# A change to a kernel

A Trainium2 kernel in Tile for eight cores. Each change is traced through the code before it is run; then its result is given, and at the end why.

## The inputs

From the reference program:

~~~python
kernel_name = 'mk_adj_resnorm_d1_adj_r2_11efc2'
_drawn_inputs = setup_float32
def setup_float32(seed: int=0):
    np.random.seed(seed)
    _w = jnp.asarray
    def _rec_inputs():
        import jax
        import jax.numpy as jnp
        _gk = jax.random.key(0)
        x = -0.0005207 + 1.001 * jax.random.normal(jax.random.fold_in(_gk, 1), (4096, 256), jnp.float32)
        _w = (1.0 + jnp.arange(4096, dtype=jnp.float32)) ** (-0.5)
        _w = _w / _w.mean()
        _pij = jnp.clip(0.00195312 * _w[:, None] * _w[None, :], 0.0, 1.0)
        _a = jax.random.uniform(jax.random.fold_in(_gk, 2), (4096, 4096)) < _pij
        _af = _a.astype(jnp.float32)
        adj = _af
        return (x, adj)
    x, adj = _rec_inputs()
    def _L0_gnn_setup():
        import jax, jax.numpy as jnp
        import numpy as np
        N = 2048
        INPUT_DIM = 256
        KEY_DIM = 64
        OUT_DIM = 256
        N_HEADS = 8
        def _xavier_normal(key, shape, gain):
            fan_in, fan_out = (shape[-2], shape[-1])
            std = gain * (2.0 / (fan_in + fan_out)) ** 0.5
            return jax.random.normal(key, shape, dtype=jnp.float32) * std
        key = jax.random.key(0)
        kx, ka, kk, kq, kv, ko = jax.random.split(key, 6)
        gain = 2.0 ** 0.5
        node_matrix = jax.random.normal(kx, (N, INPUT_DIM), dtype=jnp.float32)
        adjacency_matrix = jax.random.randint(ka, (N, N), 0, 2).astype(jnp.float32)
        Wks = _xavier_normal(kk, (N_HEADS, INPUT_DIM, KEY_DIM), gain)
        Wqs = _xavier_normal(kq, (N_HEADS, INPUT_DIM, KEY_DIM), gain)
        Wvs = _xavier_normal(kv, (N_HEADS, INPUT_DIM, KEY_DIM), gain)
        Wo = _xavier_normal(ko, (N_HEADS, KEY_DIM, OUT_DIM), gain)
        return {'node_matrix': node_matrix, 'adjacency_matrix': adjacency_matrix, 'Wks': Wks, 'Wqs': Wqs, 'Wvs': Wvs, 'Wo': Wo}
    _L0_gnn_all = _L0_gnn_setup()
    _L0_gnn_in = {k: v for k, v in _L0_gnn_all.items() if k in ('Wks', 'Wqs', 'Wvs', 'Wo')}
    del _L0_gnn_all
    return {'x': x, 'adj': adj, 'L0_gnn_Wks': _L0_gnn_in['Wks'], 'L0_gnn_Wqs': _L0_gnn_in['Wqs'], 'L0_gnn_Wvs': _L0_gnn_in['Wvs'], 'L0_gnn_Wo': _L0_gnn_in['Wo']}
def setup_float32(seed=0):
    import zlib
    import numpy as np
    out = dict(_drawn_inputs(seed))
    spreads = {}
    factors = {}
    for name, (base, spread) in spreads.items():
        noise = np.random.default_rng([zlib.crc32(name.encode()), seed]).standard_normal(out[name].shape)
        drawn = base * np.exp(spread * noise) if base else spread * noise
        out[name] = jnp.asarray(drawn.astype(out[name].dtype))
    for name, factor in factors.items():
        out[name] = (out[name] * factor).astype(out[name].dtype)
    return out
def setup_inputs():
    return {k: jnp.asarray(v).astype(jnp.bfloat16) for k, v in setup_float32(0).items()}
~~~

## The kernel

This version passes the check below. Parts that the changes do not touch are left out, as marked.

~~~python
import ml_dtypes
import numpy as np
import concourse.bass as bass
from concourse import mybir
dt = mybir.dt
ALU = mybir.AluOpType
ACTF = mybir.ActivationFunctionType
AX = mybir.AxisListType
BF, F32, I32, U32 = dt.bfloat16, dt.float32, dt.int32, dt.uint32
BIG = 1.0e16
BLOCKS = ((0, 512, 48), (512, 1024, 40), (1536, 1024, 32), (2560, 1024, 24), (3584, 512, 16))
NCAND = sum(b[2] for b in BLOCKS)
# ... lines 13 to 26 left out
def constants():
# ... lines 28 to 30 left out
    perm = np.zeros((128, 4, 512), np.float32)
    perm[n % 128, n // 128, 16 * g + k] = 1
    ind = np.zeros((128, 4, 32), np.float32)
    ind[n % 128, n // 128, g] = 2.0 ** (k + 8)
    p = np.arange(128)
    sel = np.zeros((128, 4, 2, 8, 16), np.float32)
    for t in range(4):
        for lq in range(8):
            for kk in range(16):
                sel[p % 32 == 8 * t + lq, t, kk // 8, lq, kk] = 1
    msk = np.zeros((128, 4, 32), np.float32)
    msk[p, p // 32, :] = 1
    rep = np.zeros((128, 8, 8, 16), np.float32)
    for h in range(8):
        rep[p, p // 16, h, p % 16] = -BIG
    ident = np.eye(128, dtype=np.float32)
    bits = np.zeros((128, NCAND + 5), np.int32)
    o = 0
    for start, _, cap in BLOCKS:
        bits[:, o : o + cap] = 0x40000000 | start // 512
        o += cap
    bits[:, :NCAND] |= (p // 32 << 3)[:, None]
    bits[:, NCAND] = 1 << (p % 8)
    q = 16 * g + k
    bits[q % 128, NCAND + 1 + q // 128] = n
    iota = np.arange(256, dtype=np.float32)[None, :].astype(bf)
    first = np.concatenate([ind.reshape(128, -1), ident], 1).astype(bf)
    rest = np.concatenate([a.reshape(128, -1) for a in (perm, sel, msk, rep)], 1).astype(bf)
    return first, rest, np.ascontiguousarray(bits), iota
def kernel(tc, ins, outs):
    nc = tc.nc
    x, adj = ins["x"], ins["adj"]
    wk, wq, wv, wo = (ins["L0_gnn_" + n] for n in ("Wks", "Wqs", "Wvs", "Wo"))
    out = outs[0]
    pid = nc.partition_id()
    c_first, c_rest, c_bits, c_iota = constants()
    d_first = nc.inline_tensor(c_first, name="c_first")
    d_rest = nc.inline_tensor(c_rest, name="c_rest")
    d_bits = nc.inline_tensor(c_bits, name="c_bits")
    d_iota = nc.inline_tensor(c_iota, name="c_iota")
    adj_n = adj[:, :].rearrange("(u p r) m -> r p u m", u=4, r=8)
    x_n = x[:, :].rearrange("(u p r) d -> r p u d", u=4, r=8)
    out_n = out[:, :].rearrange("(n r) d -> n (r d)", r=8)
    with tc.sbuf_pool(name="per", bufs=1) as per:
        first = per.tile([128, 256], BF, name="first")
        rest = per.tile([128, c_rest.shape[1]], BF, name="rest")
        bits = per.tile([128, NCAND + 5], I32, name="bits")
        iota = per.tile([128, 256], BF, name="iota")
        ones = per.tile([128, 32], BF, name="ones")
        eps = per.tile([128, 1], F32, name="eps")
        A = [per.tile([128, 4, cols], BF, name=f"A{b}") for b, (_, cols, _) in enumerate(BLOCKS)]
        xn = per.tile([128, 4, 256], BF, name="xn")
        xq = per.tile([128, 4, 256], BF, name="xq")
        GT = per.tile([128, 2, 32, 128], BF, name="GT")
        YT = per.tile([128, 2, 8, 512], BF, name="YT")
        wq_s = per.tile([128, 2, 8, 64], BF, name="wq_s")
        wk_s = per.tile([128, 2, 8, 64], BF, name="wk_s")
        wv_s = per.tile([128, 2, 8, 64], BF, name="wv_s")
        wo_s = per.tile([128, 4, 256], BF, name="wo_s")
        nc.vector.memset(ones[:], 1.0)
        nc.vector.memset(iota[:], 0.0)
        nc.vector.memset(eps[:], 1e-5)
        nc.scalar.dma_start(out=first[:], in_=d_first[:, :])
        nc.scalar.preload_act_table_set("natural_log_exp_and_others")
        nc.scalar.dma_start(out=iota[0:1, :], in_=d_iota[:, :])
        for b, (start, cols, _) in enumerate(BLOCKS):
            nc.sync.dma_start(out=A[b][:], in_=adj_n[bass.ds(pid, 1), :, :, start : start + cols])
            if b == 1:
                nc.sync.dma_start(out=bits[:], in_=d_bits[:, :])
        nc.sync.dma_start(out=xn[:], in_=x_n[bass.ds(pid, 1), :, :, :])
        nc.sync.dma_start(out=rest[:, 0:2048], in_=d_rest[:, 0:2048])
        for w, ws in ((wq, wq_s), (wk, wk_s)):
            for c in range(2):
                nc.sync.dma_start(out=ws[:, c, :, :], in_=w[:, c * 128 : (c + 1) * 128, :].rearrange("h d k -> d h k"))
        nc.sync.dma_start(out=rest[:, 2048:], in_=d_rest[:, 2048:])
        for c in range(2):
            nc.sync.dma_start(out=wv_s[:, c, :, :], in_=wv[:, c * 128 : (c + 1) * 128, :].rearrange("h d k -> d h k"))
        nc.sync.dma_start(out=wo_s[:], in_=wo[:, :, :].rearrange("(a b) k o -> (b k) a o", b=2))
        ind = first[:, 0:128].rearrange("p (u l) -> p u l", u=4)
        ident = first[:, 128:256]
        perm = rest[:, 0:2048].rearrange("p (u q) -> p u q", u=4)
        sel = rest[:, 2048:3072].rearrange("p (t h f) -> p t h f", t=4, h=2)
        msk = rest[:, 3072:3200].rearrange("p (s r) -> p s r", s=4)
        rep = rest[:, 3200:4224].rearrange("p (l f) -> p l f", l=8)
        bit = bits[:, NCAND : NCAND + 1]
# ... lines 116 to 162 stand in the diff
    idxS = fs.tile([128, 16], U32, name="idxS")
    B4 = fs.tile([128, 4, 192], BF, name="B4")
    B0 = fs.tile([128, 512], BF, name="B0")
    cand = fs.tile([128, NCAND], F32, name="cand")
    ki = fs.tile([128, NCAND], I32, name="ki")
# ... lines 168 to 175 stand in the diff
                v = A[b][:, u, lo - start : hi - start].rearrange("p (n r) -> p n r", r=8)[:, :, bass.ds(pid, 1)]
                d = slice((lo - 1024 * u) // 8, (hi - 1024 * u) // 8)
                if b == 0:
                    nc.vector.tensor_tensor(out=v, in0=v, in1=ident[:, d].unsqueeze(2), op=ALU.max)
# ... lines 180 to 185 stand in the diff
        io = iota.rearrange("p (e a) -> p e a", e=8)[:, :, 0 : n // 8]
        for s in range(4):
            nc.tensor.matmul(pw[32 * s : 32 * s + 32, 0:n], lhsT=ones, rhs=io, start=True, stop=False, tile_position=(0, 32 * s))
            for u in range(4):
                nc.tensor.matmul(pw[32 * s : 32 * s + 32, 0:n], lhsT=ind[:, u, :], rhs=av[:, u, s, :, :], start=False, stop=u == 3, tile_position=(0, 32 * s))
        key = fs.tile([128, 256], F32, name="key", bufs=2)
        src = pw
        for r in range(cap // 8):
            m8 = cand[:, o + 8 * r : o + 8 * r + 8]
            nc.vector.max(out=m8, in_=src[:, 0:n])
            if r < cap // 8 - 1:
# ... lines 197 to 203 stand in the diff
    sp = fs.tile([32, 64], I32, name="sp")
    k2f, srtf, spf = k2[:].bitcast(F32), srt[:].bitcast(F32), sp[:].bitcast(F32)
    def merge(lo, hi):
        for r in range(lo, hi):
            nc.vector.max(out=srtf[:, 8 * r : 8 * r + 8], in_=k2f)
            if r < 15:
                nc.vector.match_replace(out=k2f, in_to_replace=srtf[:, 8 * r : 8 * r + 8], in_values=k2f, imm_value=0.0)
    merge(0, 4)
    nodes(nc, fs, srt[:, 0:32], 128, 32, "m", idxM[:, 0:1, :])
    merge(4, 9)
    c3 = fs.tile([32, 4, 40], F32, name="c3")
    for s in range(4):
        (nc.scalar.copy if s % 2 else nc.vector.tensor_copy)(c3[:, s, :], srtf[32 * s : 32 * s + 32, 32:72])
    c3v = c3[:].rearrange("p s r -> p (s r)")
    for q in range(8):
        nc.vector.max(out=spf[:, 8 * q : 8 * q + 8], in_=c3v)
        if q < 7:
            nc.vector.match_replace(out=c3v, in_to_replace=spf[:, 8 * q : 8 * q + 8], in_values=c3v, imm_value=0.0)
    st = fs.tile([32, 2, 32], U32, name="st")
    nodes(nc, fs, sp[:], 32, 64, "s", st[:])
    stv = st[:].rearrange("p a (x y) -> p a x y", y=2)
# ... lines 225 to 231 stand in the diff
        return t
    pairs = [4, 5, 6, 7, 0, 1, 2, 3, 8, 9, 10, 11, 12, 13, 14, 15]
    members = {pr: [2 * pr, 2 * pr + 1] if pr else [1] for pr in pairs}
    xm, xs = {}, {}
    def main_rows(prs):
        for pr in prs:
            for l in members[pr]:
                xm[l] = gather(idxM[:, 0, l : l + 1], "xm", 31)
# ... lines 240 to 253 stand in the diff
    xqT = fs.tile([128, 2, 512], BF, name="xqT")
    QT = fs.tile([128, 4, 512], BF, name="QT")
    for c in range(2):
        pt = pp.tile([128, 4, 128], BF, name="pt2", tag="b")
        for a in range(4):
            nc.tensor.transpose(pt[:, a, :], wk_s[:, c, 2 * a : 2 * a + 2, :].rearrange("p a b -> p (a b)"), ident)
        nc.scalar.copy(wkT[:, :, c, :], pt[:])
    for t in (1, 0, 2, 3):
        ts = slice(128 * t, 128 * t + 128)
        pt = pp.tile([128, 256], F32, name="pxq", tag="b")
        for u in range(4):
            nc.tensor.matmul(pt[:], lhsT=perm[:, u, ts], rhs=xn[:, u, :], start=u == 0, stop=u == 3)
        nc.scalar.copy(xq[:, t, :], pt[:])
        pt = pp.tile([128, 2, 128], BF, name="pxt", tag="b")
        for c in range(2):
            nc.tensor.transpose(pt[:, c, :], xq[:, t, 128 * c : 128 * c + 128], ident)
        nc.scalar.copy(xqT[:, :, ts], pt[:])
        pq = pp.tile([128, 4, 128], F32, name="pq", tag="b")
        for a in range(4):
            for c in range(2):
                nc.tensor.matmul(pq[:, a, :], lhsT=wq_s[:, c, 2 * a : 2 * a + 2, :].rearrange("p a b -> p (a b)"), rhs=xqT[:, c, ts], start=c == 0, stop=c == 1)
        nc.scalar.mul(QT[:, :, ts], pq[:], 0.125)
        for c in range(2):
            for par in range(2):
                pg = pp.tile([128, 4, 128], F32, name="pg", tag="d")
                for i in range(4):
# ... lines 280 to 346 stand in the diff
        o = 0
        for b, (_, _, cap) in enumerate(BLOCKS):
            o += cap
            nc.vector.tensor_scalar(ovf[:, b : b + 1], cand[:, o - 1 : o], 256.0, None, ALU.is_ge)
        lim = float(np.array([0x40000000 | 1 << 13], np.int32).view(np.float32)[0])
        nc.vector.tensor_scalar(ovf[:, 5:6], srtf[:, 127:128], lim, None, ALU.is_ge)
        nc.vector.tensor_scalar(ovf[:, 6:7], srtf[:, SEG : SEG + 1], lim, None, ALU.is_ge)
        nc.vector.memset(ovf[:, 7:8], 0.0)
        nc.vector.tensor_scalar(ovf[0:32, 7:8], spf[:, 63:64], lim, None, ALU.is_ge)
        for s in range(4):
            nc.vector.memset(ovf[32 * s : 32 * s + 1, 6:8], 0.0)
# ... lines 358 to 423 stand in the diff
    t2 = pool.tile([p, n], I32, name="t2" + tag)
    t3 = pool.tile([p, n], I32, name="t3" + tag)
    nc.vector.tensor_scalar(t1[:], keys, 7, 9, ALU.bitwise_and, ALU.logical_shift_left)
    nc.vector.tensor_scalar(t2[:], keys, 10, 7, ALU.logical_shift_right, ALU.bitwise_and)
    nc.vector.scalar_tensor_tensor(t3[:], keys, 0x3F8, t2[:], ALU.bitwise_and, ALU.bitwise_or)
    nc.vector.tensor_tensor(out=t1[:], in0=t1[:], in1=t3[:], op=ALU.add)
    nc.vector.transpose(out=dst.rearrange("p a l -> p (a l)"), in_=t1[:].bitcast(U32))
def spread(nc, pool, keys, p, n, sel, msk, dst, tag, ts=(0, 1, 2, 3)):
    wb = pool.tile([p, 2, n], I32, name="wb" + tag, bufs=2)
    nc.vector.tensor_scalar(wb[:, 0, :], keys, 13, 255, ALU.logical_shift_right, ALU.bitwise_and)
    nc.vector.tensor_scalar(wb[:, 1, :], keys, 21, 255, ALU.logical_shift_right, ALU.bitwise_and)
    if msk is None:
        w = pool.tile([p, 2, n], BF, name="w" + tag)
        nc.vector.tensor_copy(out=w[:], in_=wb[:])
    else:
        w = pool.tile([p, 2, 4 * n], BF, name="w" + tag, bufs=2)
        for i in range(2):
            nc.vector.tensor_tensor(
                out=w[:, i, :].rearrange("p (s r) -> p s r", s=4),
                in0=wb[:, i, :].unsqueeze(1).to_broadcast([p, 4, n]),
                in1=msk,
                op=ALU.mult,
            )
    for j, t in enumerate(ts):
        for i in range(2):
            nc.tensor.matmul(dst[:, j, :], lhsT=sel[0:p, t, i, :], rhs=w[:, i, :], start=i == 0, stop=i == 1)
def unset(nc, pool, src, bit, dst, shape, tag):
    a = pool.tile(shape, I32, name="ua" + tag)
    nc.scalar.copy(a[:], src)
    nc.vector.tensor_scalar(a[:], a[:], bit, None, ALU.bitwise_and)
    nc.vector.tensor_scalar(dst, a[:], 0.0, None, ALU.is_equal)
def dense(tc, x, A, GT, YT, perm, ident):
    nc = tc.nc
    with tc.sbuf_pool(name="dn", bufs=1) as dn, tc.psum_pool(name="dnp", bufs=2) as pp:
        X = dn.tile([128, 32, 256], BF, name="X")
        XT = dn.tile([128, 2, 4096], BF, name="dXT")
        nc.sync.dma_start(out=X[:], in_=x[:, :].rearrange("(c p) d -> p c d", p=128))
        for a in A:
            nc.vector.tensor_scalar(a[:], a[:], -1.0, None, ALU.add)
        for half in range(2):
            for b in range(8):
                pt = pp.tile([128, 4, 128], BF, name="dpt")
                for i in range(4):
                    nc.tensor.transpose(pt[:, i, :], X[:, 4 * b + i, half * 128 : half * 128 + 128], ident)
                nc.vector.tensor_copy(out=XT[:, half, 512 * b : 512 * b + 512], in_=pt[:].rearrange("p a b -> p (a b)"))
        S = dn.tile([128, 4096], F32, name="dS")
        P = dn.tile([128, 4096], BF, name="dP")
        PT = dn.tile([128, 32, 128], BF, name="dPT")
        R = dn.tile([128, 4, 8, 16], BF, name="dR")
        mx8 = dn.tile([128, 8], F32, name="mx8")
        nm = dn.tile([128, 1], F32, name="dnm")
        sm = dn.tile([128, 1], F32, name="dsm")
        with tc.For_i(0, 32, 1) as l:
            sl = perm.rearrange("p u (l k) -> p u l k", k=16)[:, :, bass.ds(l, 1), :]
            for u in range(4):
                nc.vector.tensor_scalar(R[:, u, :, :], sl[:, u, :, :].to_broadcast([128, 8, 16]), BIG, None, ALU.mult)
            for b in range(8):
                a, o = next((A[i], 512 * b - s) for i, (s, w, _) in enumerate(BLOCKS) if s <= 512 * b < s + w)
                ps = pp.tile([128, 512], F32, name="dps")
                for c in range(2):
                    nc.tensor.matmul(ps[:], lhsT=GT[:, c, bass.ds(l, 1), :].rearrange("p a f -> p (a f)"), rhs=XT[:, c, 512 * b : 512 * b + 512], start=c == 0, stop=False)
                for u in range(4):
                    nc.tensor.matmul(ps[:], lhsT=R[:, u, :, :].rearrange("p h k -> p (h k)"), rhs=a[:, u, o : o + 512], start=False, stop=u == 3)
                nc.scalar.copy(S[:, 512 * b : 512 * b + 512], ps[:])
                nc.vector.reduce_max(out=mx8[:, b : b + 1], in_=ps[:], axis=AX.X)
            nc.vector.tensor_reduce(out=nm[:], in_=mx8[:], axis=AX.X, op=ALU.max, negate=True)
            nc.scalar.activation(P[:], S[:], ACTF.Exp, bias=nm[:], accum_out=sm[:])
            nc.vector.reciprocal(sm[:], sm[:])
            nc.vector.tensor_scalar(P[:], P[:], sm[:], None, ALU.mult)
            for b in range(8):
                pt = pp.tile([128, 4, 128], BF, name="dpt")
                for i in range(4):
                    nc.tensor.transpose(pt[:, i, :], P[:, (4 * b + i) * 128 : (4 * b + i + 1) * 128], ident)
                nc.vector.tensor_copy(out=PT[:, 4 * b : 4 * b + 4, :], in_=pt[:])
            py = pp.tile([128, 2, 128], F32, name="dpy")
            for c in range(2):
                for b in range(32):
                    nc.tensor.matmul(py[:, c, :], lhsT=X[:, b, c * 128 : c * 128 + 128], rhs=PT[:, b, :], start=b == 0, stop=b == 31)
            for c in range(2):
                nc.vector.tensor_copy(
                    out=YT[:, c, :, :].rearrange("p h (l k) -> p h l k", k=16)[:, :, bass.ds(l, 1), :],
                    in_=py[:, c, :].rearrange("p (h l k) -> p h l k", l=1, k=16),
                )
~~~

## The check

Each version is built for the chip and then run in the instruction-level simulator with its race detector on. The run must end, and the outputs must be finite and agree with the reference within bounds. A version can fail by a data race, a semaphore race, a deadlock, NaN or inf, wrong values, a read of memory that it has not written, or a refusal by the build. The simulator fills memory that was never written with NaN and refuses most reads of bytes that still belong to an earlier tile. Tile gives a tile its slot at its first write; tiles of one tag take their slots in the order in which the code first writes them, while other ready work may be reordered; a deadlock over slots is found when the kernel is built.

## Change 1, to the kernel above

~~~diff
--- before.py
+++ after.py
@@ -116,47 +116,63 @@
         rows = bits[:, NCAND + 1 :].bitcast(U32)
         every = [per.tile([128, 8, 256], BF, name=f"every{t}") for t in range(4)]
         flags = per.tile([128, 8, 16], BF, name="flags")
-        def tail(t, sb, pp, cc, recv):
-            pz = pp.tile([128, 4, 128], F32, name="pz", tag="d")
-            for a in range(4):
-                for b in range(2):
-                    for c in range(2):
-                        nc.tensor.matmul(pz[64 * b : 64 * b + 64, a, :], lhsT=wv_s[:, c, 2 * a + b, :], rhs=YT[:, c, 2 * a + b, 128 * t : 128 * t + 128], start=c == 0, stop=c == 1)
-            ZT = sb.tile([128, 4, 128], BF, name="ZT", bufs=2)
-            nc.scalar.copy(ZT[:], pz[:])
-            po = pp.tile([128, 256], F32, name="po", tag="b")
-            nc.tensor.matmul(po[:], lhsT=ident, rhs=xq[:, t, :], start=True, stop=False)
-            for a in range(4):
-                nc.tensor.matmul(po[:], lhsT=ZT[:, a, :], rhs=wo_s[:, a, :], start=False, stop=a == 3)
-            st = sb.tile([128, 6], F32, name="bst", bufs=2)
-            mv = sb.tile([128, 2], F32, name="mv", bufs=2)
-            rs = sb.tile([128, 2], F32, name="rs", bufs=2)
-            mine = sb.tile([128, 256], BF, name="mine", bufs=4)
-            nc.vector.bn_stats(out=st[:], in_=po[:])
-            nc.vector.bn_aggr(out=mv[:], in_=st[:])
-            nc.scalar.activation(rs[:, 0:1], mv[:, 1:2], ACTF.Ln, bias=eps[:])
-            nc.scalar.activation(rs[:, 1:2], rs[:, 0:1], ACTF.Exp, scale=-0.5)
-            nc.vector.tensor_scalar(mine[:], po[:], mv[:, 0:1], rs[:, 1:2], ALU.subtract, ALU.mult)
-            cc.remote_dma_broadcast_einops(every[t][:], mine[:], remote_sem=recv, repeat="R p f -> S p R f")
-            cc.wait_inc(recv, 16, acquire=[every[t][:]])
+        class Tail:
+            def __init__(self, t, sb, pp):
+                self.t, self.sb, self.pp = t, sb, pp
+            def heads(self):
+                t = self.t
+                self.pz = self.pp.tile([128, 4, 128], F32, name="pz", tag="e", bufs=1)
+                for a in range(4):
+                    for b in range(2):
+                        for c in range(2):
+                            nc.tensor.matmul(self.pz[64 * b : 64 * b + 64, a, :], lhsT=wv_s[:, c, 2 * a + b, :], rhs=YT[:, c, 2 * a + b, 128 * t : 128 * t + 128], start=c == 0, stop=c == 1)
+            def heads_out(self):
+                self.ZT = self.sb.tile([128, 4, 128], BF, name="ZT", bufs=2)
+                nc.scalar.copy(self.ZT[:], self.pz[:])
+            def outputs(self):
+                self.po = self.pp.tile([128, 256], F32, name="po", tag="e", bufs=1)
+                nc.tensor.matmul(self.po[:], lhsT=ident, rhs=xq[:, self.t, :], start=True, stop=False)
+                for a in range(4):
+                    nc.tensor.matmul(self.po[:], lhsT=self.ZT[:, a, :], rhs=wo_s[:, a, :], start=False, stop=a == 3)
+            def moments(self):
+                st = self.sb.tile([128, 6], F32, name="bst", bufs=2)
+                self.mv = self.sb.tile([128, 2], F32, name="mv", bufs=2)
+                nc.vector.bn_stats(out=st[:], in_=self.po[:])
+                nc.vector.bn_aggr(out=self.mv[:], in_=st[:])
+            def norm(self):
+                rs = self.sb.tile([128, 2], F32, name="rs", bufs=2)
+                self.mine = self.sb.tile([128, 256], BF, name="mine", bufs=4)
+                nc.scalar.activation(rs[:, 0:1], self.mv[:, 1:2], ACTF.Ln, bias=eps[:])
+                nc.scalar.activation(rs[:, 1:2], rs[:, 0:1], ACTF.Exp, scale=-0.5)
+                nc.vector.tensor_scalar(self.mine[:], self.po[:], self.mv[:, 0:1], rs[:, 1:2], ALU.subtract, ALU.mult)
+        def send(t, mine, cc):
+            cc.remote_dma_broadcast_einops(every[t][:], mine[:], remote_sem=cc.sems[t], repeat="R p f -> S p R f")
+            cc.wait_inc(cc.sems[t], 16, acquire=[every[t][:]])
+        stores = []
         def store(t):
-            nc.gpsimd.indirect_dma_start(
+            one = nc.gpsimd.indirect_dma_start(
                 out=out_n, out_offset=bass.IndirectOffsetOnAxis(ap=rows[:, t : t + 1], axis=0), in_=every[t][:].rearrange("p r d -> p (r d)"), in_offset=None
             )
+            for other in stores:
+                tc.declare_no_dep(one.ins, other, reason="the tiles hold different rows")
+            stores.append(one.ins)
         group = [list(range(8))]
         with tc.sbuf_pool(name="fast", bufs=1) as fs, tc.psum_pool(name="fastp", bufs=2) as pp:
             with tc.collective(replica_groups=group, shared_outs=[flags[:]] + [e[:] for e in every], sems=5) as cc:
-              with tc.manual_schedule(engines={mybir.EngineType.Pool}):
-                full = attention(tc, x, pid, A, xn, xq, GT, YT, wq_s, wk_s, ind, ident, iota, ones, perm, sel, msk, rep, bit, bits, flags, fs, pp, cc, tail, store)
+                full = attention(tc, x, pid, A, xn, xq, GT, YT, wq_s, wk_s, ind, ident, iota, ones, perm, sel, msk, rep, bit, bits, flags, fs, pp, cc, Tail, send, store)
         with tc.If(full > 0):
             dense(tc, x, A, GT, YT, perm, ident)
             with tc.sbuf_pool(name="again", bufs=1) as sb, tc.psum_pool(name="againp", bufs=2) as pp:
                 with tc.collective(replica_groups=group, shared_outs=[e[:] for e in every], sems=4) as cc:
                     for t in range(4):
-                        tail(t, sb, pp, cc, cc.sems[t])
+                        tl = Tail(t, sb, pp)
+                        for stage in (tl.heads, tl.heads_out, tl.outputs, tl.moments, tl.norm):
+                            stage()
+                        send(t, tl.mine, cc)
+                stores.clear()
                 for t in range(4):
                     store(t)
-def attention(tc, x, pid, A, xn, xq, GT, YT, wq_s, wk_s, ind, ident, iota, ones, perm, sel, msk, rep, bit, bits, flags, fs, pp, cc, tail, store):
+def attention(tc, x, pid, A, xn, xq, GT, YT, wq_s, wk_s, ind, ident, iota, ones, perm, sel, msk, rep, bit, bits, flags, fs, pp, cc, Tail, send, store):
     nc = tc.nc
     ovf = fs.tile([128, 8], F32, name="ovf")
     idxM = fs.tile([128, 4, 32], U32, name="idxM")
@@ -168,8 +184,10 @@
     k2 = fs.tile([128, NCAND], I32, name="k2")
     nid = fs.tile([128, 128], BF, name="nid")
     nc.vector.tensor_scalar(nid[:], ident, -1.0, 1.0, ALU.mult, ALU.add)
-    o = 0
-    for b, (start, cols, cap) in enumerate(BLOCKS):
+    PSs = [fs.tile([128, 2, 128], BF, name=f"PS{i}") for i in range(4)]
+    for t in PSs:
+        nc.vector.memset(t[:], 0.0)
+    for b, (start, cols, _) in enumerate(BLOCKS):
         for u in range(4):
             lo, hi = max(start, 1024 * u), min(start + cols, 1024 * u + 1024)
             if lo < hi:
@@ -180,6 +198,8 @@
                 else:
                     nc.gpsimd.tensor_tensor(out=v, in0=v, in1=nid[:, d].unsqueeze(2), op=ALU.mult)
                     nc.gpsimd.tensor_tensor(out=v, in0=v, in1=ident[:, d].unsqueeze(2), op=ALU.add)
+    o = 0
+    for b, (start, cols, cap) in enumerate(BLOCKS):
         n = cols // 4
         pw = pp.tile([128, 256], F32, name="pw", tag="a")
         av = A[b][:].rearrange("p u (a s e) -> p u s e a", s=4, e=8)
@@ -197,7 +217,7 @@
                 nc.vector.match_replace(out=key[:, 0:n], in_to_replace=m8, in_values=src[:, 0:n], imm_value=-1.0)
                 src = key
         sl = slice(o, o + cap)
-        (nc.gpsimd if b < 4 else nc.vector).tensor_copy(out=ki[:, sl], in_=cand[:, sl])
+        (nc.scalar.copy if b < 4 else nc.vector.tensor_copy)(ki[:, sl], cand[:, sl])
         nc.vector.scalar_tensor_tensor(k2[:, sl], ki[:, sl], 5, bits[:, sl], ALU.logical_shift_left, ALU.bitwise_or)
         o += cap
     srt = fs.tile([128, 128], I32, name="srt")
@@ -225,7 +245,7 @@
     for par in range(2):
         for hi in range(2):
             d = 64 * par + 32 * hi
-            nc.vector.tensor_copy(out=idxS[d : d + 32, :], in_=stv[:, hi, :, par])
+            spilled = nc.vector.tensor_copy(out=idxS[d : d + 32, :], in_=stv[:, hi, :, par])
     def gather(idx, name, bufs):
         t = fs.tile([128, 256], BF, name=name, bufs=bufs)
         nc.gpsimd.indirect_dma_start(out=t[:], out_offset=None, in_=x[:, :], in_offset=bass.IndirectOffsetOnAxis(ap=idx, axis=0))
@@ -240,14 +260,111 @@
     def spill_rows(prs):
         for pr in prs:
             xs[pr] = gather(idxS[:, pr : pr + 1], "xs", 16)
-    main_rows(pairs[0:6])
-    spill_rows(pairs[0:4])
-    main_rows(pairs[6:8])
-    spill_rows(pairs[4:8])
-    pb = pp.tile([128, 4, 128], F32, name="pb", tag="c")
+    class Pair:
+        def __init__(self, pr):
+            self.pr, self.gs = pr, members[pr]
+            self.g0 = self.gs[0] % 2
+        def rows(self):
+            self.pt = pp.tile([128, 2, 3, 128], BF, name="ptx", tag="a")
+            for c in range(2):
+                for l in self.gs:
+                    nc.tensor.transpose(self.pt[:, c, 2 * (l % 2), :], xm[l][:, c * 128 : c * 128 + 128], ident)
+                nc.tensor.transpose(self.pt[:, c, 1, :], xs[self.pr][:, c * 128 : c * 128 + 128], ident)
+        def rows_out(self):
+            self.XT = fs.tile([128, 2, 3, 128], BF, name="XT", bufs=3)
+            nc.scalar.copy(self.XT[:, :, self.g0 : 3, :], self.pt[:, :, self.g0 : 3, :])
+        def scores(self):
+            XTv = self.XT[:].rearrange("p c b r -> p c (b r)").rearrange("p c (g r) -> p c g r", g=2)
+            self.ps = ps = pp.tile([128, 2, 192], F32, name="ps", tag="b")
+            for l in self.gs:
+                i = l % 2
+                nc.tensor.matmul(ps[:, i, :], lhsT=GT[:, 0, l, :], rhs=XTv[:, 0, i, :], start=True, stop=False)
+                m, q = (64, 0) if i else (0, 128)
+                nc.tensor.matmul(ps[:, i, m : m + 128], lhsT=rep[:, l % 8, :], rhs=B4[:, l // 8, 0:128], start=False, stop=False, skip_group_check=True)
+                nc.tensor.matmul(ps[:, i, q : q + 64], lhsT=rep[:, l % 8, :], rhs=B4[:, l // 8, 128:192], start=False, stop=False, skip_group_check=True)
+                nc.tensor.matmul(ps[:, i, :], lhsT=GT[:, 1, l, :], rhs=XTv[:, 1, i, :], start=False, stop=True)
+        def top(self):
+            self.nm = fs.tile([128, 2], F32, name="nm", bufs=3)
+            nc.vector.tensor_reduce(out=self.nm[:, self.g0 : 2], in_=self.ps[:, self.g0 : 2, :], axis=AX.X, op=ALU.max, negate=True)
+        def exps(self):
+            self.P = fs.tile([128, 2, 192], BF, name="P", bufs=3)
+            self.sm = fs.tile([128, 2], F32, name="sm", bufs=3)
+            for l in self.gs:
+                i = l % 2
+                nc.scalar.activation(self.P[:, i, :], self.ps[:, i, :], ACTF.Exp, bias=self.nm[:, i : i + 1], accum_out=self.sm[:, i : i + 1])
+        def scale(self):
+            P, sm, g0 = self.P, self.sm, self.g0
+            if g0:
+                nc.vector.memset(P[:, 0, 128:192], 0.0)
+            nc.vector.reciprocal(sm[:, g0:2], sm[:, g0:2])
+            for l in self.gs:
+                i = l % 2
+                nc.vector.tensor_scalar(P[:, i, :], P[:, i, :], sm[:, i : i + 1], None, ALU.mult)
+        def turn(self):
+            self.pt = pp.tile([128, 3, 128], BF, name="ptp", tag="c", bufs=1)
+            Pv = self.P[:].rearrange("p g r -> p (g r)")
+            for i in range(self.g0, 3):
+                nc.tensor.transpose(self.pt[:, i, :], Pv[:, 128 * i : 128 * i + 128], ident)
+        def turn_out(self):
+            self.PT = fs.tile([128, 2, 128], BF, name="PT", bufs=3)
+            self.PS = PSs[self.pr % 4]
+            nc.vector.tensor_copy(out=self.PT[:, self.g0 : 2, :], in_=self.pt[:, 2 * self.g0 : 3 : 2, :])
+            for l in self.gs:
+                i = l % 2
+                nc.vector.tensor_copy(out=self.PS[64 * i : 64 * i + 64, i, :], in_=self.pt[64 * i : 64 * i + 64, 1, :])
+        def sums(self):
+            self.py = pp.tile([128, 2, 2, 128], F32, name="py", tag="d")
+            for l in self.gs:
+                i = l % 2
+                for c in range(2):
+                    nc.tensor.matmul(self.py[:, i, c, :], lhsT=xm[l][:, c * 128 : c * 128 + 128], rhs=self.PT[:, i, :], start=True, stop=False)
+                    nc.tensor.matmul(self.py[:, i, c, :], lhsT=xs[self.pr][:, c * 128 : c * 128 + 128], rhs=self.PS[:, i, :], start=False, stop=True)
+        def sums_out(self):
+            dst = YT[:, :, :, 32 * self.pr + 16 * self.g0 : 32 * self.pr + 32].rearrange("p c h (g k) -> p (c h) g k", k=16)
+            src = self.py[:, self.g0 : 2, :, :].rearrange("p g c (h k) -> p (c h) g k", k=16)
+            (nc.vector.tensor_copy if self.pr % 2 else nc.scalar.copy)(dst, src)
+    class Heavy:
+        def rows(self):
+            self.pt = pp.tile([128, 2, 512], BF, name="ptx0", tag="a")
+            for c in range(2):
+                for i in range(4):
+                    nc.tensor.transpose(self.pt[:, c, 128 * i : 128 * i + 128], xg[i][:, c * 128 : c * 128 + 128], ident)
+        def rows_out(self):
+            self.XT = fs.tile([128, 2, 512], BF, name="XT0")
+            nc.scalar.copy(self.XT[:], self.pt[:])
+        def scores(self):
+            self.ps = pp.tile([128, 512], F32, name="ps0", tag="b")
+            for c in range(2):
+                nc.tensor.matmul(self.ps[:], lhsT=GT[:, c, 0, :], rhs=self.XT[:, c, :], start=c == 0, stop=False)
+            nc.tensor.matmul(self.ps[:], lhsT=rep[:, 0, :], rhs=B0[:], start=False, stop=True)
+        def top(self):
+            self.nm = fs.tile([128, 1], F32, name="nm0")
+            nc.vector.tensor_reduce(out=self.nm[:], in_=self.ps[:], axis=AX.X, op=ALU.max, negate=True)
+        def exps(self):
+            self.sm = fs.tile([128, 1], F32, name="sm0")
+            self.P = fs.tile([128, 512], BF, name="P0")
+            nc.scalar.activation(self.P[:], self.ps[:], ACTF.Exp, bias=self.nm[:], accum_out=self.sm[:])
+        def scale(self):
+            nc.vector.reciprocal(self.sm[:], self.sm[:])
+            nc.vector.tensor_scalar(self.P[:], self.P[:], self.sm[:], None, ALU.mult)
+        def turn(self):
+            self.pt = pp.tile([128, 4, 128], BF, name="ptp0", tag="c", bufs=1)
+            for i in range(4):
+                nc.tensor.transpose(self.pt[:, i, :], self.P[:, 128 * i : 128 * i + 128], ident)
+        def turn_out(self):
+            self.PT = fs.tile([128, 4, 128], BF, name="PT0")
+            nc.vector.tensor_copy(out=self.PT[:], in_=self.pt[:])
+        def sums(self):
+            self.py = pp.tile([128, 2, 128], F32, name="py0", tag="d")
+            for c in range(2):
+                for i in range(4):
+                    nc.tensor.matmul(self.py[:, c, :], lhsT=xg[i][:, c * 128 : c * 128 + 128], rhs=self.PT[:, i, :], start=i == 0, stop=i == 3)
+        def sums_out(self):
+            nc.scalar.copy(YT[:, :, :, 0:16].rearrange("p c h k -> p (c h) k"), self.py[:].rearrange("p c (h k) -> p (c h) k", k=16))
+    pb = pp.tile([128, 4, 128], F32, name="pb", tag="c", bufs=1)
     spread(nc, fs, srt[:, 0:32], 128, 32, sel, msk, pb, "m")
     unset(nc, fs, pb[:], bit, B4[:, :, 0:128], [128, 4, 128], "m")
-    pb = pp.tile([128, 4, 64], F32, name="pb2", tag="c")
+    pb = pp.tile([128, 4, 64], F32, name="pb2", tag="c", bufs=1)
     spread(nc, fs, sp[:], 32, 64, sel, None, pb, "s")
     unset(nc, fs, pb[:], bit, B4[:, :, 128:192], [128, 4, 64], "s")
     wkT = fs.tile([128, 4, 2, 128], BF, name="wkT")
@@ -280,67 +397,12 @@
                     nc.tensor.matmul(pg[:, i, :], lhsT=wkT[64 * par : 64 * par + 64, i, c, :], rhs=QT[64 * par : 64 * par + 64, i, ts], start=True, stop=True)
                 dst = GT[:, c, 8 * t : 8 * t + 8, :].rearrange("p l (i b k) -> p b l i k", b=2, k=16)[:, par]
                 nc.scalar.copy(dst, pg[:].rearrange("p i (l k) -> p l i k", k=16))
-    PSs = [fs.tile([128, 2, 128], BF, name=f"PS{i}") for i in range(4)]
-    for t in PSs:
-        nc.gpsimd.memset(t[:], 0.0)
-    def pair(pr):
-        gs = members[pr]
-        pt = pp.tile([128, 2, 3, 128], BF, name="ptx", tag="a")
-        for c in range(2):
-            for l in gs:
-                nc.tensor.transpose(pt[:, c, 2 * (l % 2), :], xm[l][:, c * 128 : c * 128 + 128], ident)
-            nc.tensor.transpose(pt[:, c, 1, :], xs[pr][:, c * 128 : c * 128 + 128], ident)
-        g0 = gs[0] % 2
-        XT = fs.tile([128, 2, 3, 128], BF, name="XT", bufs=3)
-        nc.scalar.copy(XT[:, :, g0:3, :], pt[:, :, g0:3, :])
-        XTv = XT[:].rearrange("p c b r -> p c (b r)").rearrange("p c (g r) -> p c g r", g=2)
-        ps = pp.tile([128, 2, 192], F32, name="ps", tag="b")
-        for l in gs:
-            i = l % 2
-            nc.tensor.matmul(ps[:, i, :], lhsT=GT[:, 0, l, :], rhs=XTv[:, 0, i, :], start=True, stop=False)
-            m, q = (64, 0) if i else (0, 128)
-            nc.tensor.matmul(ps[:, i, m : m + 128], lhsT=rep[:, l % 8, :], rhs=B4[:, l // 8, 0:128], start=False, stop=False, skip_group_check=True)
-            nc.tensor.matmul(ps[:, i, q : q + 64], lhsT=rep[:, l % 8, :], rhs=B4[:, l // 8, 128:192], start=False, stop=False, skip_group_check=True)
-            nc.tensor.matmul(ps[:, i, :], lhsT=GT[:, 1, l, :], rhs=XTv[:, 1, i, :], start=False, stop=True)
-        nm = fs.tile([128, 2], F32, name="nm", bufs=3)
-        nc.vector.tensor_reduce(out=nm[:, g0:2], in_=ps[:, g0:2, :], axis=AX.X, op=ALU.max, negate=True)
-        P = fs.tile([128, 2, 192], BF, name="P", bufs=3)
-        if g0:
-            nc.vector.memset(P[:, 0, 128:192], 0.0)
-        sm = fs.tile([128, 2], F32, name="sm", bufs=3)
-        for l in gs:
-            i = l % 2
-            nc.scalar.activation(P[:, i, :], ps[:, i, :], ACTF.Exp, bias=nm[:, i : i + 1], accum_out=sm[:, i : i + 1])
-        nc.vector.reciprocal(sm[:, g0:2], sm[:, g0:2])
-        for l in gs:
-            i = l % 2
-            nc.vector.tensor_scalar(P[:, i, :], P[:, i, :], sm[:, i : i + 1], None, ALU.mult)
-        pt = pp.tile([128, 3, 128], BF, name="ptp", tag="c")
-        PT = fs.tile([128, 2, 128], BF, name="PT", bufs=3)
-        PS = PSs[pr % 4]
-        Pv = P[:].rearrange("p g r -> p (g r)")
-        for i in range(3):
-            if i or not g0:
-                nc.tensor.transpose(pt[:, i, :], Pv[:, 128 * i : 128 * i + 128], ident)
-        nc.vector.tensor_copy(out=PT[:, g0:2, :], in_=pt[:, 2 * g0 : 3 : 2, :])
-        for l in gs:
-            i = l % 2
-            nc.vector.tensor_copy(out=PS[64 * i : 64 * i + 64, i, :], in_=pt[64 * i : 64 * i + 64, 1, :])
-        py = pp.tile([128, 2, 2, 128], F32, name="py", tag="d")
-        for c in range(2):
-            for l in gs:
-                i = l % 2
-                nc.tensor.matmul(py[:, i, c, :], lhsT=xm[l][:, c * 128 : c * 128 + 128], rhs=PT[:, i, :], start=True, stop=False)
-                nc.tensor.matmul(py[:, i, c, :], lhsT=xs[pr][:, c * 128 : c * 128 + 128], rhs=PS[:, i, :], start=False, stop=True)
-        dst = YT[:, :, :, 32 * pr + 16 * g0 : 32 * pr + 32].rearrange("p c h (g k) -> p (c h) g k", k=16)
-        src = py[:, g0:2, :, :].rearrange("p g c (h k) -> p (c h) g k", k=16)
-        (nc.vector.tensor_copy if pr % 2 else nc.scalar.copy)(dst, src)
     def heavy_lists():
-        merge(9, 16)
+        with tc.issue_after(spilled.ins):
+            merge(9, 16)
         nodes(nc, fs, srt[:, 32:128], 128, 96, "x", idxM[:, 1:4, :])
-        xg = [gather(idxM[:, i, 0:1], f"xg{i}", 1) for i in range(4)]
         nc.scalar.copy(B0[:, 0:128], B4[:, 0, 0:128])
-        pb = pp.tile([128, 3, 128], F32, name="pb3", tag="c")
+        pb = pp.tile([128, 3, 128], F32, name="pb3", tag="c", bufs=1)
         for i in range(3):
             spread(nc, fs, srt[:, 32 + 32 * i : 64 + 32 * i], 128, 32, sel, msk, pb[:, i : i + 1, :], "m", ts=(0,))
         unset(nc, fs, pb[:], bit, B0[:, 128:512].rearrange("p (a b) -> p a b", a=3), [128, 3, 128], "x")
@@ -358,66 +420,74 @@
         flag = fs.tile([128, 16], BF, name="flag")
         nc.vector.memset(flag[:], 0.0)
         nc.vector.tensor_reduce(out=flag[:, 0:1], in_=ovf[:], axis=AX.X, op=ALU.max)
+        return flag
+    flag = heavy_lists()
+    E = mybir.EngineType
+    with tc.manual_schedule(engines={E.PE, E.Activation, E.DVE, E.Pool}):
+        main_rows(pairs[0:6])
+        spill_rows(pairs[0:4])
+        main_rows(pairs[6:8])
+        spill_rows(pairs[4:8])
+        xg = [gather(idxM[:, i, 0:1], f"xg{i}", 1) for i in range(4)]
+        main_rows(pairs[8:12])
+        spill_rows(pairs[8:12])
         cc.remote_dma_broadcast_einops(flags[:], flag[:], remote_sem=cc.sems[4], repeat="R p f -> S p R f")
         cc.wait_inc(cc.sems[4], 16, acquire=[flags[:]])
-        return xg
-    def heavy(xg):
-        XT = fs.tile([128, 2, 512], BF, name="XT0")
-        for c in range(2):
-            pt = pp.tile([128, 512], BF, name="ptx", tag="a")
-            for i in range(4):
-                nc.tensor.transpose(pt[:, 128 * i : 128 * i + 128], xg[i][:, c * 128 : c * 128 + 128], ident)
-            nc.scalar.copy(XT[:, c, :], pt[:])
-        ps = pp.tile([128, 512], F32, name="ps0", tag="b")
-        for c in range(2):
-            nc.tensor.matmul(ps[:], lhsT=GT[:, c, 0, :], rhs=XT[:, c, :], start=c == 0, stop=False)
-        nc.tensor.matmul(ps[:], lhsT=rep[:, 0, :], rhs=B0[:], start=False, stop=True)
-        nm = fs.tile([128, 1], F32, name="nm0")
-        sm = fs.tile([128, 1], F32, name="sm0")
-        P = fs.tile([128, 512], BF, name="P0")
-        nc.vector.tensor_reduce(out=nm[:], in_=ps[:], axis=AX.X, op=ALU.max, negate=True)
-        nc.scalar.activation(P[:], ps[:], ACTF.Exp, bias=nm[:], accum_out=sm[:])
-        nc.vector.reciprocal(sm[:], sm[:])
-        nc.vector.tensor_scalar(P[:], P[:], sm[:], None, ALU.mult)
-        pt = pp.tile([128, 4, 128], BF, name="ptp0", tag="c")
-        for i in range(4):
-            nc.tensor.transpose(pt[:, i, :], P[:, 128 * i : 128 * i + 128], ident)
-        PT = fs.tile([128, 4, 128], BF, name="PT0")
-        nc.vector.tensor_copy(out=PT[:], in_=pt[:])
-        py = pp.tile([128, 2, 128], F32, name="py0", tag="d")
-        for c in range(2):
-            for i in range(4):
-                nc.tensor.matmul(py[:, c, :], lhsT=xg[i][:, c * 128 : c * 128 + 128], rhs=PT[:, i, :], start=i == 0, stop=i == 3)
-        for c in range(2):
-            nc.vector.tensor_copy(out=YT[:, c, :, 0:16], in_=py[:, c, :].rearrange("p (h k) -> p h k", k=16))
-    for pr in pairs[0:4]:
-        pair(pr)
-    xg = heavy_lists()
-    main_rows(pairs[8:12])
-    spill_rows(pairs[8:12])
-    tail(1, fs, pp, cc, cc.sems[1])
-    for pr in pairs[4:8]:
-        pair(pr)
-    heavy(xg)
-    main_rows(pairs[12:16])
-    spill_rows(pairs[12:16])
-    store(1)
-    tail(0, fs, pp, cc, cc.sems[0])
-    store(0)
-    for pr in pairs[8:12]:
-        pair(pr)
-    fr = fs.tile([128, 1], BF, name="fr")
-    nc.vector.tensor_reduce(out=fr[:], in_=flags[:, :, 0], axis=AX.X, op=ALU.max)
-    pov = pp.tile([1, 1], F32, name="pov", tag="c")
-    nc.tensor.matmul(pov[:], lhsT=fr[:], rhs=ones[:, 0:1], start=True, stop=True)
-    ovi = fs.tile([1, 1], I32, name="ovi")
-    nc.vector.tensor_copy(out=ovi[:], in_=pov[:])
-    tail(2, fs, pp, cc, cc.sems[2])
-    store(2)
-    for pr in pairs[12:16]:
-        pair(pr)
-    tail(3, fs, pp, cc, cc.sems[3])
-    store(3)
+        main_rows(pairs[12:16])
+        spill_rows(pairs[12:16])
+        items = [Pair(pr) for pr in pairs[0:8]] + [Heavy()] + [Pair(pr) for pr in pairs[8:16]]
+        tails = {3: Tail(1, fs, pp), 8: Tail(0, fs, pp), 12: Tail(2, fs, pp), 16: Tail(3, fs, pp)}
+        n = len(items)
+        for k in range(-1, n + 5):
+            it = lambda j: items[j] if 0 <= j < n else None
+            tl = lambda j: tails.get(j)
+            cur, nxt, prv, old = it(k), it(k + 1), it(k - 1), it(k - 2)
+            if cur:
+                cur.scores()
+            if nxt:
+                nxt.rows()
+            if cur:
+                cur.top()
+            if prv:
+                prv.turn()
+            if old:
+                old.sums()
+            if nxt:
+                nxt.rows_out()
+            if t := tl(k - 4):
+                t.outputs()
+            if t := tl(k - 3):
+                t.heads()
+            if cur:
+                cur.exps()
+            if t := tl(k - 3):
+                t.heads_out()
+            if prv:
+                prv.turn_out()
+            if t := tl(k - 4):
+                t.moments()
+            if old:
+                old.sums_out()
+            if cur:
+                cur.scale()
+            if t := tl(k - 4):
+                t.norm()
+            if k == 15:
+                send(1, tails[3].mine, cc)
+                send(0, tails[8].mine, cc)
+                store(1)
+                store(0)
+            if k == 17:
+                send(2, tails[12].mine, cc)
+                store(2)
+                fr = fs.tile([128, 1], BF, name="fr")
+                nc.vector.tensor_reduce(out=fr[:], in_=flags[:, :, 0], axis=AX.X, op=ALU.max)
+                pov = pp.tile([1, 1], F32, name="pov", tag="c", bufs=1)
+                nc.tensor.matmul(pov[:], lhsT=fr[:], rhs=ones[:, 0:1], start=True, stop=True)
+                ovi = fs.tile([1, 1], I32, name="ovi")
+                nc.vector.tensor_copy(out=ovi[:], in_=pov[:])
+        send(3, tails[16].mine, cc)
+        store(3)
     return nc.values_load(ovi[0:1, 0:1], min_val=0, max_val=128)
 def nodes(nc, pool, keys, p, n, tag, dst):
     t1 = pool.tile([p, n], I32, name="t1" + tag)
~~~

### Trace

1. The diff, in order.
   - `tail` becomes `Tail`, whose pz and po take a new PSUM tag "e", bufs=1. `send` takes over the broadcast and the wait on `cc.sems[t]`.
   - `store` adds `tc.declare_no_dep` between scatters into `out_n`.
   - The Pool-only manual schedule around the call is removed, and the again block runs the stages in order and clears `stores`.
   - The PS memsets move to the front and to Vector. The diagonal loop over A is split from the `pw` loop.
   - The `ki` copy goes to Scalar for b < 4.
   - `spilled` names a copy, and `merge(9, 16)` is issued after it.
   - `Pair` and `Heavy` split the old bodies into stages, and tag "c" becomes bufs=1.
   - `heavy_lists` returns `flag`. Gathers, broadcasts, a 23-trip loop and sends move into a manual schedule of PE, Activation, DVE and Pool.

2. PSUM space. Tags a, b and d keep two slots, and c and e have one: 2+2+2+1+1 = 8 banks of 2 KiB, the whole of PSUM. Every "c" tile (pb, pb2, pb3, ptp, ptp0, pov) carries bufs=1. The largest tiles are exactly one bank: ptx0 is 2·512·2 = 2048 bytes, py is 2·2·128·4 = 2048, and pz is 2048. The sum closes at eight.

3. A split loop. Does `pw` still see finished diagonals? The first loop writes views of `A[b]` and the second reads them through `av`, so Tile tracks the dependency by tile. `o = 0` now stands before the loop that uses it. The `ki` copy converts integers below 2^24 (65535·256+255), exact in Scalar's fp32. Cand and ki are SBUF tiles, legal there.

4. `issue_after(spilled.ins)`. Could spilled depend on merge(9, 16)? It reads st, hence sp, hence c3 from `srtf[..., 32:72]`, which merge(4, 9) finishes. No path leads back, so the edge adds no cycle.

5. First trips. At k=-1 only `rows` and `rows_out` of item 0 run. At k=0: scores(0), rows(1), top(0), rows_out(1), exps(0), scale(0). At k=1: scores(1), rows(2), turn(0), turn_out(0). At k=2: sums(0), sums_out(0). Each consumer stands after its producer in program order: turn(0) needs scale(0) of the trip before, and sums(0) needs turn_out(0).

6. Slots in a middle trip, k=8 (cur = Heavy, prv = item 7, old = item 6). `scores` takes a "b" slot whose earlier reader, exps of item 6, ran at k=6. `rows` of item 9 takes an "a" slot whose earlier user left at rows_out in k=6. `turn` of item 7 needs the only "c" slot, freed by turn_out(6) at k=7. `sums` of item 6 needs the "d" slot of item 4, freed at sums_out in k=6. Every release stands earlier on its engine, and none waits for a later PE instruction. Before the loop, pb3 precedes the first ptp in "c", pg precedes py in "d", and nothing of heavy_lists depends on the loop.

7. Tag "e". Tails are keyed 3, 8, 12, 16: heads at 6, 11, 15, 19 and outputs at 7, 12, 16, 20. pz is freed by heads_out in the trip before po is written, and po by norm in that same trip. The closest pair is norm at 12 and heads at 15, or norm at 16 and heads at 19, so one slot suffices.

8. Are all YT columns present for each tail? t=1 needs l 8 to 15, pairs 4 to 7, items 0 to 3; item 3's sums_out is at k=5 and heads at 6. t=0 needs pairs 0 to 3 and Heavy (item 8), done at k=10, heads at 11. t=2 ends at item 12, k=14, heads at 15. t=3 ends at item 16, k=18, heads at 19. The loop ends at k=21, so norm at 20 runs.

9. Pair 0, g0=1. P's group 0 tail is memset in `scale`, before `turn` reads columns 128 to 383; exps wrote 192 to 383. XT blocks 1 and 2 cover g=1's columns 192 to 383. PT index 1 takes pt[2]. PS row half 64 to 127 is written and its other half is zero from the early memset. Nothing unwritten is read.

10. `sums` now has l outside and c inside. Each region py[:, i, c, :] gets start then stop back to back. The Trainium skill's PSUM page says a first_mm clears bits over the whole bank and keeps data, and here every group is closed before the next start. Heavy's `sums_out` merges (c h) with strides 4096 and 512, which is consistent since 8·512 = 4096.

11. Buffer reuse. P, XT, PT, nm and sm have 3 slots and live at most two trips. PSs index pr % 4: pairs 4, 5, 6, 7, 0… reuse a tile after four trips, while its reader runs one trip after the write. xm has 31 slots for 15·2+1 = 31 tiles, xs 16 for 16, mine 4 for 4: no gather waits for a slot.

12. Pool order: gathers, flag broadcast, wait on sems[4], more gathers, send 1, wait, send 0, wait, stores, send 2, wait, store, send 3. At k=15 `tails[3].mine` (k=7) and `tails[8].mine` (k=12) exist; at k=17 `tails[12].mine` exists from k=16; the last send follows k=20. All cores send in the same order, and each send depends only on earlier work plus earlier waits. `fr` on DVE at k=17 waits for flags whose send is early on every core. No circle appears across cores. Each semaphore has one broadcast and one wait of 16, so no increments mix.

13. `pov` at k=17 uses "c" after turn_out of item 16 and is freed by the ovi copy. No later turn exists: prv at k=18 is item 17, which is None.

14. Stores without an edge. Could two scatters touch the same rows? `rows` column t holds `bits[q % 128, NCAND+1+q // 128] = n`, with q = 16g+k. The lines defining g and k are left out. The perm matrix built from the same q and n is used as a permutation, so the four columns name different n, with 2048 elements per n under `(n r) d`. The addresses are therefore disjoint. In the If block `stores.clear()` leaves the edges to the earlier scatters in place. A detector counting the whole output as each scatter's footprint would object.

15. Weighing. No certain fault was found. The riskiest new access is the set of unordered scatters into `out_n`, closed by the distinct row indices in `bits`. Next is the single "c" slot, closed by turn_out standing one trip ahead of the next turn. The forecast is a pass, with the undeclared details of the scatter edge as the remaining doubt.

Verdict before the run: it passes the check (chance of passing: 77 in 100).

### Result

The version passed the check.

## Why change 1 passed

A near version read memory that it had not written, or went out of bounds:

~~~text
concourse.bass_interp.WorkerFailure: Worker process crashed during simulation: 1 (exit code 1), 2 (exit code 1), 3 (exit code 1), 4 (exit code 1), 5 (exit code 1), 6 (exit code 1), 7 (exit code 1), 8 (exit code 1)
Worker 1 raised RuntimeError: Attempt to read data for sbuf tensor YT_118 (id: 20) accessed memory that's partially uninitialized
(The other workers' errors are in this exception's `raised`, and on stderr.)
~~~

From that version to this one:

~~~diff
--- before.py
+++ after.py
@@ -455,15 +455,15 @@
             if nxt:
                 nxt.rows_out()
+            if t := tl(k - 4):
+                t.outputs()
             if t := tl(k - 3):
-                t.outputs()
-            if t := tl(k - 2):
                 t.heads()
             if cur:
                 cur.exps()
-            if t := tl(k - 2):
+            if t := tl(k - 3):
                 t.heads_out()
             if prv:
                 prv.turn_out()
-            if t := tl(k - 3):
+            if t := tl(k - 4):
                 t.moments()
             if old:
@@ -471,12 +471,12 @@
             if cur:
                 cur.scale()
-            if t := tl(k - 3):
+            if t := tl(k - 4):
                 t.norm()
-            if k == 14:
+            if k == 15:
                 send(1, tails[3].mine, cc)
                 send(0, tails[8].mine, cc)
                 store(1)
                 store(0)
-            if k == 15:
+            if k == 17:
                 send(2, tails[12].mine, cc)
                 store(2)
~~~

The place most easily broken is the trip in which a tail reads `YT`. `heads()` reads all 128 columns of block t in `YT`, and `sums_out()` fills those columns, 32 for a pair (pair 0 and `Heavy` fill 16 each). Tail 1 has key 3, so `if t := tl(k - 3):` runs its `heads()` at k=6. The last item it needs, item 3 (pair 7, columns 224 to 255), runs `old.sums_out()` at k=5. The other tails keep the same one-trip gap: 10 then 11, 14 then 15, 18 then 19.

The near version ran `t.heads()` under `tl(k - 2)`, that is at k=5 for key 3. In that trip `t.heads()` stands above `old.sums_out()`, so the matmuls read columns 224 to 255 before any instruction had written them. The read comes first in program order, so Tile has no earlier write of those columns to make it wait for. The message, "sbuf tensor YT_118 ... partially uninitialized", names the tensor but no instruction; the matmuls of `heads()` are the only reads of `YT` in the printed code.

Two rules decide it: a tile's dependencies follow the order in which the code writes and reads it, and the simulator refuses most reads of unwritten bytes, these matmuls' among them. Moving `heads` one trip later puts the read after the write.

On a chip. No chip run of this version is shown, and a pass in the simulator leaves that open.

The trace in hindsight. Step 8 decided it: it counted `sums_out` at 5, 10, 14, 18 against `heads` at 6, 11, 15, 19, exactly the gap that the near version lacked. Step 15 ranked the scatters as riskiest instead.

Step 12 is false in "wait on sems[4], more gathers, send 1, wait, send 0, wait": `cc.wait_inc` by default executes nothing on Pool and holds no engine; later accesses to the `acquire=` buffers wait. Step 11 says PS tiles are reused "after four trips"; pairs 0 to 3 (items 4 to 7) give way to pairs 8 to 11 (items 9 to 12) after five, because `Heavy` sits between.

Step 14 rests on left-out lines for g, k and n. The pass settles in the simulator its doubt about the scatters that `tc.declare_no_dep` leaves unordered.

To carry over. When a loop is software-pipelined by hand, for each consumer compute the trip of the last producer it needs, and if both fall in one trip check which call stands first in the body.
